# A change to a kernel

A Trainium2 kernel in raw Bass. Each change is traced through the code before it is run; then its result is given, and at the end why.

## The inputs

From the reference program:

~~~python
kernel_name = 'mk_adaln_d2_jaxref_r8_19e8a1'
~~~

The reference program's inputs, by name, type and shape:

~~~text
L0_attn_x: float32 [1, 2048, 128]
L0_attn_ln_w: float32 [4, 128]
L0_attn_ln_b: float32 [4, 128]
L0_attn_log_dt: float32 [4, 128]
L0_attn_A_re_log: float32 [4, 128, 32]
L0_attn_A_im: float32 [4, 128, 32]
L0_attn_C_re: float32 [4, 128, 32]
L0_attn_C_im: float32 [4, 128, 32]
L0_attn_D_skip: float32 [4, 128]
L0_attn_W_out: float32 [4, 256, 128]
L0_attn_b_out: float32 [4, 256]
L0_ffn_P_w: float32 [64, 128]
L0_ffn_U1: float32 [12, 64]
L0_ffn_U2: float32 [12, 64]
L0_ffn_U3: float32 [12, 64]
L0_ffn_W1: float32 [12, 512, 128]
L0_ffn_W2: float32 [12, 128, 512]
L0_ffn_b2: float32 [12, 128]
L0_c: float32 [1, 128]
L0_wmod: float32 [128, 768]
L1_attn_Wq: float32 [128, 128]
L1_attn_Wf: float32 [128, 128]
L1_attn_Wi: float32 [128, 128]
L1_attn_Wo: float32 [128, 128]
L1_ffn_wqkv: float32 [2, 128, 1536]
L1_ffn_q_scale: float32 [2, 64]
L1_ffn_k_scale: float32 [2, 64]
L1_ffn_wo: float32 [2, 512, 128]
L1_ffn_ln_g: float32 [2, 128]
L1_ffn_ln_b: float32 [2, 128]
L1_ffn_w1: float32 [2, 128, 682]
L1_ffn_b1: float32 [2, 682]
L1_ffn_w2: float32 [2, 341, 128]
L1_ffn_b2: float32 [2, 128]
L1_c: float32 [1, 128]
L1_wmod: float32 [128, 768]
~~~

## The kernel

This version passes the check below. Parts that the changes do not touch are left out, as marked.

~~~python
import math
from contextlib import ExitStack
import numpy as np
import concourse.bass as bass
from concourse import mybir
STAGE = "full"
F32 = mybir.dt.float32
F32R = mybir.dt.float32r
ALU = mybir.AluOpType
ACT = mybir.ActivationFunctionType
AX = mybir.AxisListType
P = 128
N_TOK = 2048
TILES = N_TOK // P
BLOCKS = N_TOK // 512
EPS_LN = 1e-5
S4_LAYERS = 4
MODES = 32
GROUPS = P // MODES
HG = P // GROUPS
CHUNK = 64
# ... lines 22 to 31 left out
PIECES = 4
PIECE = HG // PIECES
# ... lines 34 to 36 left out
AHEAD = 3
LIN_HEADS, LIN_DIM = 16, 8
DEPTH, HEADS, HEAD_DIM, WINDOW = 2, 8, 64, 64
FF = int(P * 4 * 2 / 3)
FF_CHUNKS = [(0, P), (P, P), (2 * P, FF - 2 * P)]
KEYS = WINDOW + P
QK_SCALE = 8.0
MASKED = -1e30
def rotary_tables():
    half = np.arange(0, HEAD_DIM, 2, dtype=np.float32)
    inv = (1.0 / 10000.0 ** (half / HEAD_DIM)).astype(np.float32)
    t = np.arange(N_TOK, dtype=np.float32)
    freqs = (t[:, None] * inv[None, :]).astype(np.float32).astype(np.float64)
    base = (half.astype(np.float64) + 0.4 * HEAD_DIM) / (1.4 * HEAD_DIM)
    power = (t.astype(np.float64) - N_TOK // 2) / float(WINDOW // 2)
    scale = base[None, :] ** power[:, None]
    cos, sin = np.cos(freqs), np.sin(freqs)
    two = lambda a, b: np.concatenate([a, b], axis=1).astype(np.float32)
# ... lines 55 to 63 left out
class Chain:
    def __init__(self, engine, semaphore):
        self.engine, self.semaphore = engine, semaphore
        self.n = self.base = self.seen = 0
    def mark(self, instruction):
        instruction.then_inc(self.semaphore, 1)
        self.seen += 1
        self.n = self.base + self.seen
    def wait(self):
        self.engine.wait_ge(self.semaphore, self.n)
# ... lines 74 to 78 left out
        self.base, self.seen = step * per_step + self.start, 0
        self.n = self.base
    def leave(self, steps):
        assert self.seen == self.per_step, (self.seen, self.per_step)
        self.n = self.base = self.start + steps * self.per_step
        self.seen = 0
def program(nc, dram, out, stage):
    ctx = ExitStack()
    with ctx:
        sems = {}
        def sem(name):
            if name not in sems:
                sems[name] = ctx.enter_context(nc.semaphore(name))
            return sems[name]
# ... lines 93 to 106 left out
        bank = [ctx.enter_context(nc.psum_tensor(f"bank{i}", [P, 512], F32)) for i in range(8)]
# ... lines 108 to 119 left out
        top = [0]
        def keep(*dims, parts=P):
            n = int(np.prod(dims))
            for start, end, tensor in stretches:
                if top[0] < end < top[0] + n:
                    top[0] = end
            at = top[0]
            top[0] += n
            return carve(at, *dims, parts=parts)
# ... lines 129 to 131 left out
        hT = keep(N_TOK)
# ... lines 133 to 136 left out
        mod = keep(12)
        one_plus = keep(12)
# ... lines 139 to 152 left out
        top[0] = phase_base = KEPT
# ... lines 154 to 163 left out
        z_tok = keep(TILES, P)
# ... lines 165 to 193 left out
        top[0] = phase_base
# ... lines 195 to 211 left out
        top[0] = at_shares
        moe_norm = keep(TILES, P)
# ... lines 214 to 220 left out
        top8 = keep(TILES * ROUTERS, 8)
# ... lines 222 to 241 stand in the diff
        wo_sb = keep(4, P)
        wf1_sb = keep(2 * FF)
        wf2_sb = keep(3, P)
        cols = keep(9)
        qk_rows = keep(4, HEAD_DIM)
        mask_sb = keep(KEYS)
        norms = keep(TILES, 2, HEADS)
        inv_norm = keep(TILES, 2, HEADS)
        row_max = keep(2, HEADS)
        row_scale = keep(2, HEADS)
# ... lines 252 to 258 stand in the diff
        v_tok = keep(TILES, 512)
        v_low = keep(TILES, 256, parts=HEAD_DIM)
        at_work = top[0]
        scaled = keep(4, TILES, HEAD_DIM)
        q_rot = keep(2, 512)
        k_rot = keep(2, 512)
        rot_tmp = keep(4, 512)
        squares = keep(4, 512)
        top[0] = at_work
        scores = keep(2 * HEADS, KEYS)
        probs_own = keep(2 * HEADS, P)
        probs_before = keep(2 * HEADS * WINDOW)
        probsT = keep(3 * 4, P)
        oT = keep(4, 512)
# ... lines 273 to 278 stand in the diff
        LN_A, LN_B, LN_C, LN_D = 0, 1 + S4_LAYERS, 2 + S4_LAYERS, 3 + S4_LAYERS
# ... lines 280 to 289 stand in the diff
                last.then_inc(sem("ln_tokens"), 1)
        def ln_pe_back(pe, n, normed):
            for b in range(BLOCKS):
                pe.wait_ge(sem("ln_normed" if b < 2 else "ln_normed_act"), going_back(n) * 2 + b % 2 + 1)
                for t in range(4):
                    c = 4 * b + t
                    last = nc.tensor.transpose(bank[4 + b][:, t * P:(t + 1) * P], normed[:, c, :], ident)
                last.then_inc(sem("ln_back"), 1)
        def ln_dve_stats(dve, n):
            for half in range(2):
# ... lines 300 to 304 left out
                dve.wait_ge(sem("ln_stats"), n * TILES + 8 * (half + 1))
# ... lines 306 to 312 stand in the diff
                for t in range(4):
                    c = 4 * b + t
                    last = nc.vector.tensor_scalar(normed[:, c, :], bank[b][:, t * P:(t + 1) * P],
# ... lines 316 to 321 stand in the diff
                tiles = slice(8 * half, 8 * half + 8)
                pool.wait_ge(sem("ln_aggr"), n * TILES + 8 * (half + 1))
                G_.tensor_tensor(var_eps[:, tiles], mean_var[:, tiles, 1], eps_col[:, tiles], ALU.add).then_inc(sem("ln_eps"), 1)
                if half and shared:
                    G_.tensor_tensor(neg_mean, mean_var[:, tiles, 0], neg_one, ALU.mult)
                pool.wait_ge(sem("ln_eps"), n * 2 + half + 1)
                G_.tensor_tensor(rstd[:, tiles], var_eps[:, tiles], neg_half[:, tiles], ALU.pow).then_inc(sem("ln_rstd"), 1)
# ... lines 329 to 335 stand in the diff
                    c = 4 * b + t
# ... lines 337 to 348 stand in the diff
            dve.wait_ge(sem("s4_exps"), G + 1)
# ... lines 350 to 352 left out
            V.tensor_tensor(mag, dta[:, 0, :].unsqueeze(2).to_broadcast([P, HG, NEAR]),
                            expo[:, 0:NEAR].unsqueeze(1).to_broadcast([P, HG, NEAR]), ALU.mult).then_inc(sem("s4_marg"), 1)
# ... lines 355 to 409 left out
        def s4_dve_layer(dve, chain, L, more):
# ... lines 411 to 463 left out
            for b in range(BLOCKS):
                dve.wait_ge(sem("s4_sig"), L * BLOCKS + b + 1)
                sl = slice(512 * b, 512 * b + 512)
                link(V.scalar_tensor_tensor(glu_sig[:, sl], bank[4 + 2 * (b % 2)][:, :], b_out[:, 0:1],
                                            glu_sig[:, sl], ALU.add, ALU.mult))
# ... lines 469 to 475 stand in the diff
                T.matmul(bank[4 + k][0:GROUPS, :], sel[:, 0, :], k_re[:, PIECE * k:PIECE * (k + 1), :], start=True, stop=False)
# ... lines 477 to 483 left out
            pe.sem_inc(sem("turn"), 1)
            for q in range(HG // 2):
# ... lines 486 to 489 left out
                pe.sem_inc(sem("turn"), 1)
# ... lines 491 to 517 left out
                    pe.wait_ge(sem("s4_h"), L * BLOCKS + b - 1)
# ... lines 519 to 522 left out
        def s4_act_magnitudes(act, G):
            A = nc.scalar
# ... lines 525 to 532 left out
        def s4_act_sines(act, G, which, done):
            A = nc.scalar
# ... lines 535 to 541 left out
        def s4_act_layer(act, L, more):
            A = nc.scalar
            if more:
                s4_act_magnitudes(act, L + 1)
            for k in range(PIECES):
                act.wait_ge(sem("s4_k_ps"), L * (PIECES + 1) + k + 1)
                src = bank[4 + k][0:GROUPS, :].rearrange("p (a b) -> p a b", a=PIECE)
# ... lines 549 to 608 left out
        def s4_sp_layer(sp, L, first, more):
            whole = (lambda x: x) if isinstance(L, int) else sp.snap
            one, rows, k_out = whole(L + 1), whole((L + 1) * (PIECES + 1)), whole(L * 16 + 16)
# ... lines 612 to 619 left out
                sp.wait_ge(sem("s4_h"), h)
# ... lines 621 to 626 left out
            for ri, src in ((0, pow_re), (1, pow_im)):
                for g in range(GROUPS):
                    at = CHUNK + MODES * ri
                    sp.dma_start(tp[at:at + MODES, HG * g:HG * (g + 1), :], src[32 * g:32 * g + 32]).then_inc(sem("s4_pow_moved"), 16)
            sp.wait_ge(sem("s4_k_rows"), rows)
# ... lines 632 to 635 left out
            for g in range(GROUPS):
                src = bass.AP(tensor=k_pad.tensor, offset=g * HG * 2 * CHUNK, ap=[[1, CHUNK], [2 * CHUNK, HG], [1, CHUNK]])
                sp.dma_start(tp[0:CHUNK, HG * g:HG * (g + 1), :], src).then_inc(sem("s4_toep_in"), 16)
            sp.wait_ge(sem("s4_u"), one)
            turn()
            for ri, src in ((0, u_re), (1, u_im)):
                for g in range(GROUPS):
                    at = CHUNK + MODES * ri
# ... lines 644 to 650 stand in the diff
            act.wait_ge(sem("moe_shifted"), 1)
            A.activation(weight, logit, ACT.Exp).then_inc(sem("moe_exp"), 1)
            act.wait_ge(sem("moe_w2_in"), 16)
            for e in range(EXPERTS):
                A.activation(w2_high_s[:, e], w2_low[:, e], ACT.Copy).then_inc(sem("moe_w2_high"), 1)
            def high(b, e):
                act.wait_ge(sem("moe_raw"), b * EXPERTS + e + 1)
                A.activation(x_high_s[:, e % AHEAD, :], x_low[:, e % AHEAD, :], ACT.Copy).then_inc(sem("moe_x_high"), 1)
            def block_of_tokens(b, more):
                for e in range(AHEAD, EXPERTS):
                    high(b, e)
                for m in range(HID_CHUNKS):
                    act.wait_ge(sem("moe_h"), b * HID_CHUNKS + m + 1)
                    A.activation(hid_low[:, m, :], bank[m][:, :], ACT.Gelu)
                    A.activation(hid_high_s[:, m, :], bank[m][:, :], ACT.Gelu).then_inc(sem("moe_hid_high"), 1)
                if more:
                    for e in range(AHEAD):
                        high(b + 1, e)
            for e in range(AHEAD):
                high(0, e)
            with act.Fori(0, BLOCKS - 1) as b:
                block_of_tokens(b, more=True)
# ... lines 673 to 679 stand in the diff
            groups = TILES * ROUTERS
# ... lines 681 to 697 left out
            V.tensor_tensor(g3(logit), g3(logit), top8[:, :, 0:1].to_broadcast(wide), ALU.subtract).then_inc(sem("moe_shifted"), 1)
# ... lines 699 to 702 left out
            link(V.tensor_tensor(above, above, equal, ALU.add))
            dve.wait_ge(sem("moe_exp"), 1)
            link(V.tensor_tensor(weight, weight, above, ALU.mult))
            link(V.tensor_reduce(total, g3(weight), AX.X, ALU.add))
            link(V.reciprocal(total, total))
            V.tensor_tensor(g3(weight), g3(weight), total.unsqueeze(2).to_broadcast(wide), ALU.mult).then_inc(sem("moe_weight"), 1)
# ... lines 709 to 723 stand in the diff
                V.tensor_tensor(x_low[:, e % AHEAD, :], hT[:, cols], share1[:, e, :], ALU.mult).then_inc(sem("moe_raw"), 1)
            def low(b, e):
                dve.wait_ge(sem("moe_x_high"), b * EXPERTS + e + 1)
                V.tensor_tensor(x_low_s[:, e % AHEAD, :], x_low[:, e % AHEAD, :], x_high_s[:, e % AHEAD, :],
                                ALU.subtract).then_inc(sem("moe_x_low"), 1)
            def block_of_tokens(b, more):
                for e in range(AHEAD, EXPERTS):
# ... lines 731 to 734 left out
                dve.sem_inc(sem("moe_share_free1"), 1)
# ... lines 736 to 739 left out
                dve.wait_ge(sem("moe_share_in2"), b * 16 + 16)
# ... lines 741 to 758 left out
                cols = slice(512 * b, 512 * b + 512) if isinstance(b, int) else bass.ts(b, 512)
# ... lines 760 to 769 left out
            chain.leave(BLOCKS - 1)
            block_of_tokens(BLOCKS - 1, more=False)
        def moe_pe(pe):
            T = nc.tensor
            pe.wait_ge(sem("x_s4"), BLOCKS)
            ln_pe_tokens(pe, xT)
# ... lines 776 to 782 stand in the diff
                pe.wait_ge(sem("moe_addr"), c // 4 + 1)
# ... lines 784 to 798 left out
            with pe.Fori(0, BLOCKS) as b:
                for e in range(EXPERTS):
                    pe.wait_ge(sem("moe_x_low"), b * EXPERTS + e + 1)
                    for m in range(HID_CHUNKS):
                        cols = slice(m * P, (m + 1) * P)
# ... lines 804 to 825 left out
                for e in range(2, EXPERTS):
                    pe.wait_ge(sem("moe_y_read"), b * EXPERTS + e + 1)
                    for m in range(HID_CHUNKS):
                        last = output(e, m)
# ... lines 830 to 836 stand in the diff
                    c, j = 2 * k + i // 2, i % 2
                    last = A.activation(soft[:, c, j, :], bank[k][:, i * P:(i + 1) * P], ACT.Exp,
                                        bias=neg_max[:, c, j:j + 1], accum_out=soft_sum[:, c, j:j + 1])
                last.then_inc(sem("gla_exp"), 1)
            for b in range(BLOCKS):
                act.wait_ge(sem("gla_T_ps"), 2 * b + 2)
                sl = slice(512 * b, 512 * b + 512)
                A.activation(keepT[:, sl], bank[2 * b % 8 + 1][:, :], ACT.Copy)
# ... lines 845 to 851 stand in the diff
                                bank[k][:, :].rearrange("p (i d) -> p i d", i=4), AX.X, ALU.max,
                                negate=True).then_inc(sem("gla_max"), 1)
            for k in range(8):
                dve.wait_ge(sem("gla_exp"), k + 1)
                two = slice(2 * k, 2 * k + 2)
                link(V.reciprocal(soft_sum[:, two, :], soft_sum[:, two, :]))
                link(V.tensor_scalar(soft_sum[:, two, 0:1], soft_sum[:, two, 0:1], LIN_DIM ** -0.5, None, ALU.mult))
# ... lines 859 to 861 left out
            for b in range(BLOCKS):
                dve.wait_ge(sem("gla_T_ps"), 2 * b + 1)
                V.tensor_copy(qT[:, 512 * b:512 * b + 512], bank[2 * b % 8][:, :]).then_inc(sem("gla_q"), 1)
            dve.wait_ge(sem("gla_k"), BLOCKS)
            for v in range(LIN_DIM):
                i = v % 2
                for b in range(BLOCKS):
                    dve.wait_ge(sem("gla_v_ps"), BLOCKS * v + b + 1)
                    sl = slice(512 * b, 512 * b + 512)
                    V.tensor_tensor(kv[i][:, sl], bank[b][:, :], kT[:, sl], ALU.mult).then_inc(sem("gla_kv"), 1)
# ... lines 872 to 874 left out
                V.tensor_tensor_scan(state[i], keepT, kv[i], 0.0, ALU.mult, ALU.add).then_inc(sem("gla_state"), 1)
            for b in range(BLOCKS):
                dve.wait_ge(sem("gla_o_ps"), b + 1)
                sl = slice(512 * b, 512 * b + 512)
                V.scalar_tensor_tensor(xT[:, sl], bank[4 + b][:, :], gate[:, 8:9], xT[:, sl], ALU.mult, ALU.add).then_inc(sem("gla_x"), 1)
        def gla_pe(pe):
            T = nc.tensor
            pe.wait_ge(sem("moe_x"), BLOCKS + 1)
# ... lines 883 to 889 stand in the diff
                    last.then_inc(sem("gla_logit_ps"), 1)
# ... lines 891 to 897 left out
            def values(v):
                for b in range(BLOCKS):
                    if v:
                        pe.wait_ge(sem("gla_kv"), BLOCKS * (v - 1) + b + 1)
                    T.matmul(bank[b][:, :], wi_sb[:, v, :], hT[:, 512 * b:512 * b + 512], start=True, stop=True).then_inc(sem("gla_v_ps"), 1)
# ... lines 903 to 905 left out
            for v in range(LIN_DIM):
# ... lines 907 to 909 left out
                for b in range(BLOCKS):
                    last = T.matmul(bank[4 + b][:, :], wo8_sb[:, v, :], read[v % 2][:, 512 * b:512 * b + 512],
                                    start=(v == 0), stop=(v == LIN_DIM - 1))
                    if v == LIN_DIM - 1:
                        last.then_inc(sem("gla_o_ps"), 1)
                if v < LIN_DIM - 1:
                    last.then_inc(sem("gla_read_used"), 1)
        PROJECTED = ((0, 1, 2), (3, 6, 7))
# ... lines 918 to 924 stand in the diff
                        q, k, v = PROJECTED[c % 2]
# ... lines 926 to 928 left out
                        A.activation(squares[:, 2 * (c % 2)], bank[q][:, :], ACT.Square).then_inc(sem("ff_sq"), 1)
                        A.activation(squares[:, 2 * (c % 2) + 1], bank[k][:, :], ACT.Square).then_inc(sem("ff_sq"), 1)
                    if c:
                        act.wait_ge(sem("ff_norm2"), L * TILES + c)
                        A.activation(norms[:, c - 1], norms[:, c - 1], ACT.Sqrt).then_inc(sem("ff_norm"), 1)
                    if c < TILES:
# ... lines 935 to 937 left out
                        A.activation(v_tok[:, c, :], bank[v][:, :], ACT.Copy).then_inc(sem("ff_v"), 1)
# ... lines 939 to 943 left out
                def exponentials(c):
                    act.wait_ge(sem("at_bias"), L * TILES + c + 1)
                    first = WINDOW if c == 0 else 0
                    for h in range(HEADS):
                        i = HEADS * (c % 2) + h
                        A.activation(scores[:, i, first:KEYS], scores[:, i, first:KEYS], ACT.Exp,
                                     scale=row_scale[:, c % 2, h:h + 1], bias=row_bias[:, c % 2, h:h + 1],
                                     accum_out=row_sum[:, c % 2, h:h + 1]).then_inc(sem("at_exp"), 1)
                exponentials(0)
                for c in range(TILES):
                    if c + 1 < TILES:
                        exponentials(c + 1)
                    act.wait_ge(sem("at_PT_ps"), L * 3 * TILES + 3 * c + 3)
                    A.activation(probsT[:, 4:8, :], bank[4][:, :].rearrange("p (a b) -> p a b", a=4), ACT.Copy).then_inc(sem("at_PT_act"), 1)
                    act.wait_ge(sem("at_o_ps"), L * TILES + c + 1)
                    if c % 4 == 0 and c:
# ... lines 960 to 970 stand in the diff
                        k = n * b + i
                        act.wait_ge(sem("ff_ag_ps"), L * n * BLOCKS + k + 1)
                        if b:
# ... lines 974 to 988 stand in the diff
                V.tensor_copy(sT[HEAD_DIM:P, 1:N_TOK], hT[HEAD_DIM:P, 0:N_TOK - 1]).then_inc(sem(name), 1)
            with dve.Fori(0, DEPTH) as L:
                chain.body(L, FF_DVE_LINKS)
                shift("ff_s")
                dve.wait_ge(sem("ff_tables"), L + 1)
                for c in range(TILES + 1):
                    i = c % 2
                    for j, dst in ((0, q_rot), (1, k_rot)):
                        if c < TILES:
# ... lines 998 to 1000 left out
                            src = bank[PROJECTED[i][j]]
                            row = scaled[:, 2 * j, c, :].unsqueeze(1).to_broadcast([P, HEADS, HEAD_DIM])
                            V.tensor_tensor(dst[:, i].rearrange("p (h d) -> p h d", h=HEADS),
                                            src[:, :].rearrange("p (h d) -> p h d", h=HEADS), row, ALU.mult)
                            row = scaled[:, 2 * j + 1, c, :].rearrange("p (s d) -> p s d", s=2).unsqueeze(1).to_broadcast([P, HEADS, 2, HEAD_DIM // 2])
                            V.tensor_tensor(rot_tmp[:, 2 * i + j].rearrange("p (h s d) -> p h s d", h=HEADS, s=2),
                                            src[:, :].rearrange("p (h s d) -> p h s d", h=HEADS, s=2)[:, :, ::-1, :],
                                            row, ALU.mult).then_inc(sem("ff_rot"), 1)
                        if j == 1 and c:
                            dve.wait_ge(sem("ff_norm"), L * TILES + c)
                            V.reciprocal(inv_norm[:, c - 1], norms[:, c - 1]).then_inc(sem("ff_inv"), 1)
# ... lines 1012 to 1016 left out
                dve.wait_ge(sem("ff_inv"), L * TILES + TILES)
                dve.sem_inc(sem("ff_wqkv_free"), 1)
                def masked(c, ks):
                    i = c % 2
                    first = WINDOW if c == 0 else 0
                    if c >= 2:
                        dve.wait_ge(sem("at_P"), L * TILES + c - 1)
# ... lines 1024 to 1030 left out
                def maxima(c):
                    i = c % 2
                    first = WINDOW if c == 0 else 0
# ... lines 1034 to 1040 left out
                        dve.wait_ge(sem("at_P"), L * TILES + c - 1)
                    V.reciprocal(row_inv[:, c % 2], row_sum[:, c % 2]).then_inc(sem("at_inv"), 1)
# ... lines 1043 to 1051 left out
                for c in range(TILES):
# ... lines 1053 to 1055 left out
                        dve.wait_ge(sem("at_PT_ps"), L * 3 * TILES + 3 * c + k + 1)
# ... lines 1057 to 1066 left out
                    V.tensor_copy(oT[HEAD_DIM:P, :, (c % 4) * P:(c % 4 + 1) * P],
                                  bank[7][HEAD_DIM:P, :].rearrange("p (j t) -> p j t", j=4)).then_inc(sem("at_o_odd"), 1)
                    if c % 4 == 0 and c:
                        attended(c // 4 - 1)
                attended(BLOCKS - 1)
                dve.wait_ge(sem("at_h"), L * BLOCKS + BLOCKS)
# ... lines 1073 to 1079 stand in the diff
                    sl = slice(512 * b, 512 * b + 512)
                    V.scalar_tensor_tensor(hT[:, sl], bank[4 + b % 2][:, :], cols[:, 6:7], hT[:, sl], ALU.add, ALU.add).then_inc(sem("ff_x"), 1)
                for b in range(BLOCKS):
                    for i, (at, size) in enumerate(FF_CHUNKS):
                        k = n * b + i
                        dve.wait_ge(sem("ff_gelu"), L * n * BLOCKS + k + 1)
                        V.scalar_tensor_tensor(ff_h[0:size, n * (b % 2) + i, :], bank[FF_BANKS[i][0]][0:size, :], cols[0:size, i:i + 1],
                                               ff_g[0:size, i, :], ALU.add, ALU.mult).then_inc(sem("ff_act"), 1)
# ... lines 1088 to 1091 left out
                dve.sem_inc(sem("ff_w_free"), 1)
            chain.leave(DEPTH)
            for b in range(BLOCKS):
                sl = slice(512 * b, 512 * b + 512)
                V.scalar_tensor_tensor(xT[:, sl], hT[:, sl], gate[:, 11:12], xT[:, sl], ALU.mult, ALU.add).then_inc(sem("x_ff"), 1)
        def ff_pe(pe):
            T = nc.tensor
# ... lines 1099 to 1105 stand in the diff
                def project(c):
                    q, k, v = PROJECTED[c % 2]
                    if c >= 2:
                        pe.wait_ge(sem("ff_rot"), L * 2 * TILES + 2 * (c - 1))
# ... lines 1110 to 1128 left out
                def score(c, ks):
                    first = WINDOW if c == 0 else 0
# ... lines 1131 to 1147 left out
                    last.then_inc(sem("at_PT_ps"), 1)
# ... lines 1149 to 1153 left out
                for c in range(TILES):
# ... lines 1155 to 1159 left out
                    pe.wait_ge(sem("at_P"), L * TILES + c + 1)
# ... lines 1161 to 1174 left out
                    for m in range(HEADS // 2):
# ... lines 1176 to 1181 left out
                        if c:
                            T.matmul(even, v_low[:, c - 1, HEAD_DIM * m:HEAD_DIM * (m + 1)], probsT[0:WINDOW, 8 + m, :], start=False, stop=True)
                            last = T.matmul(odd, v_tok[HEAD_DIM:P, c - 1, P * m + HEAD_DIM:P * (m + 1)], probsT[WINDOW:P, 8 + m, :], start=False, stop=True)
# ... lines 1185 to 1188 left out
                pe.wait_ge(sem("ff_s2"), L + 1)
# ... lines 1190 to 1196 stand in the diff
                        pe.wait_ge(sem("ff_x"), L * BLOCKS + b - 1)
                    for i, (at, size) in enumerate(FF_CHUNKS):
                        last = T.matmul(bank[4 + b % 2][:, :], wf2_sb[0:size, i, :], ff_h[0:size, n * (b % 2) + i, :],
# ... lines 1200 to 1210 stand in the diff
                        if b and i == 1:
# ... lines 1212 to 1215 left out
        def _(sp):
# ... lines 1217 to 1221 left out
            sp.dma_start(expo, dram["expo"].to_broadcast([P, N_EXP])).then_inc(sem("s4_consts_in"), 16)
# ... lines 1223 to 1229 left out
            if stage != "s4d":
                sp.wait_ge(sem("x_s4"), BLOCKS)
                for dst, name in ((pw_sb, "pw"), (u_sb, "u"), (b2_sb, "b2")):
                    sp.dma_start(dst, dram[name]).then_inc(sem("moe_consts_in"), 16)
# ... lines 1234 to 1238 left out
                with sp.Fori(0, BLOCKS) as b:
                    free = sp.snap(b + 1)
                    for r, (dst, name) in enumerate(((share1, "1"), (share2, "2"))):
# ... lines 1242 to 1254 stand in the diff
                    sp.wait_ge(sem("ff_wqkv_free"), one)
                    sp.sem_inc(sem("turn"), 1)
                    sp.dma_start(wqkv_sb, dram["wqkv"][L]).then_inc(sem("ff_wqkv_in"), 16)
                    sp.dma_start(qk_rows, dram["qk_rows"][L]).then_inc(sem("ff_wqkv_in"), 16)
                    sp.wait_ge(sem("ff_tables_free"), one)
                    sp.sem_inc(sem("turn"), 1)
                    sp.dma_start(scaled, dram["tables"]).then_inc(sem("ff_wqkv_in"), 16)
                    sp.wait_ge(sem("ff_w_free"), one)
                    sp.sem_inc(sem("turn"), 1)
                    for dst, name in ((wo_sb, "wo"), (wf1_sb, "wf1"), (wf2_sb, "wf2"), (cols, "cols")):
                        sp.dma_start(dst, dram[name][L]).then_inc(sem("ff_w_in"), 16)
            sp.wait_ge(sem("result"), BLOCKS)
            sp.dma_start(out.rearrange("o (c i) d -> i (o c) d", i=P), ff_norm).then_inc(sem("stored"), 16)
            sp.wait_ge(sem("stored"), 16)
        @block.gpsimd
        def _(pool):
# ... lines 1271 to 1288 left out
            ln_pool(pool, LN_S4 + S4_LAYERS - 1, shared=False)
            if stage != "s4d":
                ln_pool(pool, LN_B, shared=True)
                for w_high_s, w_low, w_low_s, n in ((w1_high_s, w1_low, w1_low_s, "1"), (w2_high_s, w2_low, w2_low_s, "2")):
                    for e in range(EXPERTS):
                        pool.wait_ge(sem(f"moe_w{n}_high"), e + 1)
# ... lines 1295 to 1300 stand in the diff
                    if v >= 2:
                        pool.wait_ge(sem("gla_read_used"), v - 1)
# ... lines 1303 to 1341 stand in the diff
            nc.scalar.activation(cond_sig, cond, ACT.Sigmoid).then_inc(sem("cond_sig"), 1)
            act.wait_ge(sem("mod_ready"), 1)
            s4_act_magnitudes(act, 0)
# ... lines 1345 to 1351 stand in the diff
            if stage != "s4d":
                moe_act(act)
            if stage not in ("s4d", "moe"):
                gla_act(act)
            if stage == "full":
                ff_act(act)
            for b in range(BLOCKS):
                act.wait_ge(sem("result_ps"), b + 1)
                nc.scalar.activation(ff_norm[:, 4 * b:4 * b + 4, :], bank[b][:, :].rearrange("p (a b) -> p a b", a=4), ACT.Copy).then_inc(sem("result"), 1)
        @block.vector
        def _(dve):
# ... lines 1363 to 1370 left out
            link(V.tensor_copy(mod, bank[7][:, 0:12]))
            V.tensor_scalar(mod_sign, mod, 0.0, 2.0, ALU.is_ge, ALU.mult)
            V.tensor_scalar(one_plus, mod, 1.0, None, ALU.add)
            link(V.scalar_tensor_tensor(mod_abs, mod, -1.0, mod, ALU.mult, ALU.max))
            link(V.tensor_scalar(mod_abs, mod_abs, 0.25, None, ALU.max))
# ... lines 1376 to 1382 stand in the diff
            with dve.Fori(0, S4_LAYERS - 1) as L:
                chain.body(L, S4_DVE_LINKS)
                s4_dve_layer(dve, chain, L, more=True)
            chain.leave(S4_LAYERS - 1)
            s4_dve_layer(dve, chain, S4_LAYERS - 1, more=False)
            dve.wait_ge(sem("s4_h"), S4_LAYERS * BLOCKS)
            for b in range(BLOCKS):
                sl = slice(512 * b, 512 * b + 512)
                V.scalar_tensor_tensor(xT[:, sl], hT[:, sl], gate[:, 2:3], xT[:, sl], ALU.mult, ALU.add).then_inc(sem("x_s4"), 1)
# ... lines 1392 to 1399 left out
        def _(pe):
# ... lines 1401 to 1410 left out
            pe.wait_ge(sem("mod_ready"), 1)
# ... lines 1412 to 1430 left out
def kernel(**inputs):
# ... lines 1432 to 1457 left out
    qk_rows = np.stack([qs, swap(qs), ks, swap(ks)], axis=1)
    b1 = arr("L1_ffn_b1")
    cols = np.zeros((DEPTH, P, 9), np.float32)
# ... lines 1461 to 1497 left out
~~~

## The check

Each version is built for the chip and then run in the instruction-level simulator with its race detector on. The run must end, and the outputs must be finite and agree with the reference within bounds. A version can fail by a data race, a semaphore race, a deadlock, NaN or inf, wrong values, a read of memory that it has not written, or a refusal by the build. The simulator fills memory that was never written with NaN and refuses most reads of bytes that still belong to an earlier tile.

## Change 1, to the kernel above

~~~diff
--- before.py
+++ after.py
@@ -222,20 +222,6 @@
         room = keep(TILES * ROUTERS)
         total = keep(TILES * ROUTERS)
         top[0] = phase_base
-        gla_norm = keep(TILES, P)
-        wqf_sb = keep(2 * P)
-        wi_sb = keep(LIN_DIM, P)
-        wo8_sb = keep(LIN_DIM, P)
-        soft = keep(TILES, 2, P)
-        neg_max = keep(TILES, 2)
-        soft_sum = keep(TILES, 2)
-        qT = keep(N_TOK)
-        keepT = keep(N_TOK)
-        kT = keep(N_TOK)
-        kv = [keep(N_TOK) for _ in range(2)]
-        state = [keep(N_TOK) for _ in range(2)]
-        read = [keep(N_TOK) for _ in range(2)]
-        top[0] = phase_base
         sT = keep(N_TOK)
         nT = sT
         wqkv_sb = keep(3 * HEADS * HEAD_DIM)
@@ -252,7 +238,7 @@
         row_bias = keep(2, HEADS)
         row_sum = keep(2, HEADS)
         row_inv = keep(2, HEADS)
-        at_heads = top[0]
+        after_weights = at_heads = top[0]
         qhT = keep(4, N_TOK)
         khT = keep(4, N_TOK)
         ff_norm = carve(at_heads, TILES, P)
@@ -273,6 +259,21 @@
         top[0] = at_work + 4 * TILES * HEAD_DIM
         ff_g = keep(3, 512)
         ff_h = keep(6, 512)
+        top[0] = after_weights
+        gla_norm = keep(TILES, P)
+        wqf_sb = keep(2 * P)
+        wi_sb = keep(LIN_DIM, P)
+        wo8_sb = keep(LIN_DIM, P)
+        soft = keep(TILES, 2, P)
+        neg_max = keep(TILES, 2)
+        soft_sum = keep(TILES, 2)
+        qT = keep(N_TOK)
+        keepT = keep(N_TOK)
+        kT = keep(N_TOK)
+        kv = [keep(N_TOK) for _ in range(2)]
+        state = [keep(N_TOK) for _ in range(2)]
+        read = [keep(N_TOK) for _ in range(2)]
+        assert top[0] <= at_work
         share_d = nc.dram_tensor("share_d", [ROUTERS * EXPERTS, N_TOK], F32, kind="Internal").ap()
         k_pad = nc.dram_tensor("k_pad", [P, 2 * CHUNK], F32, kind="Internal").ap()
         block = ctx.enter_context(nc.Block())
@@ -280,10 +281,10 @@
         LN_S4, LN_FF = 1, 4 + S4_LAYERS
         def going_back(n):
             return n if isinstance(n, int) and n == LN_A else n - S4_LAYERS
-        def ln_pe_tokens(pe, src, written=None, base=0):
+        def ln_pe_tokens(pe, src, written=None):
             for b in range(BLOCKS):
                 if written is not None:
-                    pe.wait_ge(sem(written), base + b + 1)
+                    written(b)
                 for t in range(4):
                     c = 4 * b + t
                     last = nc.tensor.transpose(bank[b][:, t * P:(t + 1) * P], src[:, c * P:(c + 1) * P], ident)
@@ -306,7 +307,7 @@
                 nc.vector.memset(turn_mark[:, half:half + 1], 0.0)
                 for c in range(8 * half, 8 * half + 8):
                     nc.vector.bn_aggr(mean_var[:, c, :], stats[:, c, :]).then_inc(sem("ln_aggr"), 1)
-        def ln_dve(dve, n, normed):
+        def ln_dve(dve, n, normed, dst, scale, bias):
             ln_dve_stats(dve, n)
             dve.wait_ge(sem("ln_rstd"), n * 2 + 1)
             for b in range(2):
@@ -316,6 +317,10 @@
                                                    mean_var[:, c, 0:1], rstd[:, c:c + 1],
                                                    ALU.subtract, ALU.mult)
                 last.then_inc(sem("ln_normed"), 1)
+            for b in range(2):
+                dve.wait_ge(sem("ln_back"), going_back(n) * BLOCKS + b + 1)
+                nc.vector.tensor_scalar(dst[:, 512 * b:512 * b + 512], bank[4 + b][:, :], scale, bias,
+                                        ALU.mult, ALU.add).then_inc(sem("ln_out_dve"), 1)
         def ln_pool(pool, n, shared):
             G_ = nc.gpsimd
             for half in range(2):
@@ -329,7 +334,7 @@
             if shared:
                 pool.wait_ge(sem("ln_rstd"), n * 2 + 2)
                 G_.tensor_tensor(shift, neg_mean, rstd[:, tiles], ALU.mult).then_inc(sem("ln_shift"), 1)
-        def ln_act_normalise(act, n, normed):
+        def ln_act(act, n, normed, dst, scale, bias):
             act.wait_ge(sem("ln_shift"), going_back(n) + 1)
             for b in (2, 3):
                 for t in range(4):
@@ -337,12 +342,13 @@
                     last = nc.scalar.activation(normed[:, c, :], bank[b][:, t * P:(t + 1) * P], ACT.Identity,
                                                 bias=shift[:, c - 8:c - 7], scale=rstd[:, c:c + 1])
                 last.then_inc(sem("ln_normed_act"), 1)
-        def ln_act(act, n, normed, out_name, dst, scale, bias):
-            ln_act_normalise(act, n, normed)
-            for b in range(BLOCKS):
+            for b in (2, 3):
                 act.wait_ge(sem("ln_back"), going_back(n) * BLOCKS + b + 1)
                 nc.scalar.activation(dst[:, 512 * b:512 * b + 512], bank[4 + b][:, :], ACT.Identity,
-                                     bias=bias, scale=scale).then_inc(sem(out_name), 1)
+                                     bias=bias, scale=scale).then_inc(sem("ln_out_act"), 1)
+        def ln_out(engine, n, blocks):
+            for b in blocks:
+                engine.wait_ge(sem("ln_out_dve" if b < 2 else "ln_out_act"), going_back(n) * 2 + b % 2 + 1)
         CLOSE, FAR = slice(0, NEAR), slice(NEAR, N_EXP)
         def s4_dve_angles(dve, G):
             V = nc.vector
@@ -469,7 +475,8 @@
                 V.tensor_tensor(hT[:, sl], hT[:, sl], glu_sig[:, sl], ALU.add).then_inc(sem("s4_h"), 1)
         def s4_pe_layer(pe, L, first):
             T = nc.tensor
-            ln_pe_tokens(pe, hT, "ln_out" if first else "s4_h", 0 if first else (L - 1) * BLOCKS)
+            ln_pe_tokens(pe, hT, (lambda b: ln_out(pe, LN_A, (b,))) if first else
+                         (lambda b: pe.wait_ge(sem("s4_h"), (L - 1) * BLOCKS + b + 1)))
             pe.wait_ge(sem("s4_k_re"), L + 1)
             pe.wait_ge(sem("s4_k_im"), L + 1)
             for k in range(PIECES):
@@ -644,7 +651,7 @@
                     sp.dma_start(zu[at:at + MODES, HG * g:HG * (g + 1), :], src[32 * g:32 * g + 32]).then_inc(sem("s4_u_moved"), 16)
         def moe_act(act):
             A = nc.scalar
-            ln_act(act, LN_B, moe_norm, "ln_out", hT, one_plus[:, 4:5], mod[:, 3:4])
+            ln_act(act, LN_B, moe_norm, hT, one_plus[:, 4:5], mod[:, 3:4])
             act.wait_ge(sem("moe_w1_in"), 16)
             for e in range(EXPERTS):
                 A.activation(w1_high_s[:, e, :], w1_low[:, e, :], ACT.Copy).then_inc(sem("moe_w1_high"), 1)
@@ -673,7 +680,7 @@
             block_of_tokens(BLOCKS - 1, more=False)
         def moe_dve(dve, link):
             V = nc.vector
-            ln_dve(dve, LN_B, moe_norm)
+            ln_dve(dve, LN_B, moe_norm, hT, one_plus[:, 4:5], mod[:, 3:4])
             link(V.memset(fresh, 1.0))
             g3 = lambda t: t.rearrange("p c (r e) -> p (c r) e", r=ROUTERS)
             flat = lambda t: t.rearrange("p c e -> p (c e)")
@@ -709,15 +716,15 @@
             for b in range(BLOCKS):
                 dve.wait_ge(sem("moe_wT_ps"), b + 1)
                 V.tensor_copy(weightT[:, 512 * b:512 * b + 512], bank[b][0:36, :]).then_inc(sem("moe_wT"), 1)
-            dve.wait_ge(sem("ln_out"), 2 * BLOCKS)
+            ln_out(dve, LN_B, range(BLOCKS))
         def moe_dve_blocks(dve, chain):
             V = nc.vector
             for name, n in (("moe_share_free1", 1), ("moe_share_free2", 1), ("moe_y_read", 2), ("moe_x", 1)):
                 dve.sem_inc(sem(name), n)
             def raw(b, e):
                 n = b * EXPERTS + e
-                if e == 0:
-                    dve.wait_ge(sem("moe_share_in1"), b * 16 + 16)
+                if e in (0, AHEAD):
+                    dve.wait_ge(sem("moe_share_in1" if e else "moe_share_in0"), b * 16 + 16)
                 if not isinstance(n, int) or n >= AHEAD:
                     dve.wait_ge(sem("moe_x_used"), n - AHEAD + 1)
                 cols = slice(512 * b, 512 * b + 512) if isinstance(b, int) else bass.ts(b, 512)
@@ -776,7 +783,7 @@
             ln_pe_back(pe, LN_B, moe_norm)
             pe.wait_ge(sem("moe_consts_in"), 48)
             for b in range(BLOCKS):
-                pe.wait_ge(sem("ln_out"), BLOCKS + b + 1)
+                ln_out(pe, LN_B, (b,))
                 T.matmul(bank[b][0:ADDR, :], pw_sb, hT[:, 512 * b:512 * b + 512], start=True, stop=True).then_inc(sem("moe_addr_ps"), 1)
             half = TILES // 2
             for c in range(TILES):
@@ -830,7 +837,7 @@
                     last.then_inc(sem("moe_y_ps"), 1)
         def gla_act(act):
             A = nc.scalar
-            ln_act(act, LN_C, gla_norm, "ln_out", hT, one_plus[:, 7:8], mod[:, 6:7])
+            ln_act(act, LN_C, gla_norm, hT, one_plus[:, 7:8], mod[:, 6:7])
             for k in range(8):
                 act.wait_ge(sem("gla_max"), k + 1)
                 for i in range(4):
@@ -845,7 +852,9 @@
                 A.activation(kT[:, sl], bank[2 * b % 8 + 1][:, :], ACT.Copy, scale=-1.0, bias=1.0).then_inc(sem("gla_k"), 1)
         def gla_dve(dve, link):
             V = nc.vector
-            ln_dve(dve, LN_C, gla_norm)
+            for name in ("ff_wqkv_free", "ff_w_free", "ff_tables_free"):
+                dve.sem_inc(sem(name), 1)
+            ln_dve(dve, LN_C, gla_norm, hT, one_plus[:, 7:8], mod[:, 6:7])
             for k in range(8):
                 dve.wait_ge(sem("gla_logit_ps"), k + 1)
                 V.tensor_reduce(neg_max[:, 2 * k:2 * k + 2, :].rearrange("p c j -> p (c j)"),
@@ -883,7 +892,7 @@
             ln_pe_tokens(pe, xT)
             ln_pe_back(pe, LN_C, gla_norm)
             pe.wait_ge(sem("gla_w_in"), 48)
-            pe.wait_ge(sem("ln_out"), 3 * BLOCKS)
+            ln_out(pe, LN_C, range(BLOCKS))
             for c in range(TILES):
                 last = T.matmul(bank[c // 2][:, 256 * (c % 2):256 * (c % 2) + 256], hT[:, c * P:(c + 1) * P], wqf_sb, start=True, stop=True)
                 if c % 2:
@@ -918,7 +927,7 @@
         FF_BANKS = ((0, 1), (2, 3), (6, 7))
         def ff_act(act):
             A = nc.scalar
-            ln_act(act, LN_D, ff_norm, "ln_out", hT, one_plus[:, 10:11], mod[:, 9:10])
+            ln_act(act, LN_D, ff_norm, hT, one_plus[:, 10:11], mod[:, 9:10])
             with act.Fori(0, DEPTH) as L:
                 for c in range(TILES + 1):
                     if c < TILES:
@@ -960,11 +969,7 @@
                         act.wait_ge(sem("at_wo_ps"), L * BLOCKS + c // 4)
                     A.activation(oT[0:HEAD_DIM, :, (c % 4) * P:(c % 4 + 1) * P], bank[6][0:HEAD_DIM, :].rearrange("p (j t) -> p j t", j=4),
                                  ACT.Copy).then_inc(sem("at_o_even"), 1)
-                ln_act_normalise(act, LN_FF + L, ff_norm)
-                for b in range(BLOCKS):
-                    act.wait_ge(sem("ln_back"), (LN_FF - S4_LAYERS) * BLOCKS + L * BLOCKS + b + 1)
-                    A.activation(nT[:, 512 * b:512 * b + 512], bank[4 + b][:, :], ACT.Identity, bias=cols[:, 8:9],
-                                 scale=cols[:, 7:8]).then_inc(sem("ff_nT"), 1)
+                ln_act(act, LN_FF + L, ff_norm, nT, cols[:, 7:8], cols[:, 8:9])
                 n = len(FF_CHUNKS)
                 for b in range(BLOCKS):
                     for i, (at, size) in enumerate(FF_CHUNKS):
@@ -974,15 +979,44 @@
                             act.wait_ge(sem("ff_act"), L * n * BLOCKS + k - n + 1)
                         A.activation(ff_g[0:size, i, :], bank[FF_BANKS[i][1]][0:size, :], ACT.Gelu,
                                      bias=cols[0:size, 3 + i:4 + i]).then_inc(sem("ff_gelu"), 1)
+        def ff_pool_tables(pool, L):
+            pool.wait_ge(sem("ff_wqkv_in"), L * 48 + 48)
+            for i in range(4):
+                row = qk_rows[:, i, :].unsqueeze(1).to_broadcast([P, TILES, HEAD_DIM])
+                last = nc.gpsimd.tensor_tensor(scaled[:, i], scaled[:, i], row, ALU.mult)
+            last.then_inc(sem("ff_tables"), 1)
+        def ff_pool_layer(pool, chain, L):
+            for c in range(TILES + 1):
+                if c:
+                    pool.wait_ge(sem("ff_inv"), L * TILES + c)
+                    chain.wait()
+                    k8 = k_rot[:, (c - 1) % 2].rearrange("p (h d) -> p h d", h=HEADS)
+                    nc.gpsimd.tensor_tensor(k8, k8, inv_norm[:, c - 1, 1, :].unsqueeze(2).to_broadcast([P, HEADS, HEAD_DIM]),
+                                            ALU.mult).then_inc(sem("ff_k"), 1)
+                if c < TILES:
+                    i = c % 2
+                    pool.wait_ge(sem("ff_rot"), L * 2 * TILES + 2 * c + 1)
+                    nc.gpsimd.tensor_tensor(q_rot[:, i], q_rot[:, i], rot_tmp[:, 2 * i], ALU.add).then_inc(sem("ff_q"), 1)
+                    pool.wait_ge(sem("ff_rot"), L * 2 * TILES + 2 * c + 2)
+                    chain.mark(nc.gpsimd.tensor_tensor(k_rot[:, i], k_rot[:, i], rot_tmp[:, 2 * i + 1], ALU.add))
+            for c in range(TILES):
+                pool.wait_ge(sem("at_inv"), L * TILES + c + 1)
+                if c >= 2:
+                    pool.wait_ge(sem("at_PT_ps"), L * 3 * TILES + 3 * (c - 1))
+                two = slice(HEADS * (c % 2), HEADS * (c % 2 + 1))
+                inv = lambda n: row_inv[:, c % 2].unsqueeze(2).to_broadcast([P, HEADS, n])
+                if c:
+                    nc.gpsimd.tensor_tensor(probs_before.rearrange("p (h j) -> p h j", j=WINDOW)[:, two],
+                                            scores[:, two, 0:WINDOW], inv(WINDOW), ALU.mult)
+                nc.gpsimd.tensor_tensor(probs_own[:, two], scores[:, two, WINDOW:KEYS], inv(P),
+                                        ALU.mult).then_inc(sem("at_P"), 1)
+            ln_pool(pool, LN_FF + L, shared=True)
         def ff_dve(dve, chain):
             V = nc.vector
             link = chain.link
-            ln_dve(dve, LN_D, ff_norm)
+            ln_dve(dve, LN_D, ff_norm, hT, one_plus[:, 10:11], mod[:, 9:10])
             dve.wait_ge(sem("ff_consts_in"), 16)
-            dve.wait_ge(sem("ln_out"), 4 * BLOCKS)
-            dve.sem_inc(sem("ff_wqkv_free"), 1)
-            dve.sem_inc(sem("ff_w_free"), 1)
-            dve.sem_inc(sem("ff_tables_free"), 1)
+            ln_out(dve, LN_D, range(BLOCKS))
             def shift(name):
                 V.memset(sT[HEAD_DIM:P, 0:1], 0.0)
                 V.tensor_copy(sT[0:HEAD_DIM, :], hT[0:HEAD_DIM, :])
@@ -1073,7 +1107,7 @@
                 dve.wait_ge(sem("at_o_even"), L * TILES + TILES)
                 dve.sem_inc(sem("ff_tables_free"), 1)
                 shift("ff_s2")
-                ln_dve(dve, LN_FF + L, ff_norm)
+                ln_dve(dve, LN_FF + L, ff_norm, nT, cols[:, 7:8], cols[:, 8:9])
                 n = len(FF_CHUNKS)
                 def fed(b):
                     dve.wait_ge(sem("ff_y_ps"), L * BLOCKS + b + 1)
@@ -1099,7 +1133,7 @@
             pe.wait_ge(sem("gla_x"), BLOCKS)
             ln_pe_tokens(pe, xT)
             ln_pe_back(pe, LN_D, ff_norm)
-            pe.wait_ge(sem("ln_out"), 4 * BLOCKS)
+            ln_out(pe, LN_D, range(BLOCKS))
             with pe.Fori(0, DEPTH) as L:
                 pe.wait_ge(sem("ff_s"), L + 1)
                 pe.wait_ge(sem("ff_wqkv_in"), L * 48 + 48)
@@ -1190,7 +1224,6 @@
                 ln_pe_tokens(pe, sT)
                 ln_pe_back(pe, LN_FF + L, ff_norm)
                 n = len(FF_CHUNKS)
-                pe.wait_ge(sem("ff_nT"), L * BLOCKS + BLOCKS)
                 def feed(b):
                     pe.wait_ge(sem("ff_act"), L * n * BLOCKS + n * (b + 1))
                     if b >= 2:
@@ -1200,11 +1233,14 @@
                                         start=(i == 0), stop=(i == n - 1))
                     last.then_inc(sem("ff_y_ps"), 1)
                 for b in range(BLOCKS):
+                    ln_out(pe, LN_FF + L, (b,))
                     rhs = nT[:, 512 * b:512 * b + 512]
                     for i, (at, size) in enumerate(FF_CHUNKS):
                         a_bank, g_bank = FF_BANKS[i]
                         if b:
                             pe.wait_ge(sem("ff_act"), L * n * BLOCKS + n * (b - 1) + i + 1)
+                        elif i == 2:
+                            ln_out(pe, LN_FF + L, (2, 3))
                         T.matmul(bank[g_bank][0:size, :], wf1_sb[:, FF + at:FF + at + size], rhs, start=True, stop=True)
                         T.matmul(bank[a_bank][0:size, :], wf1_sb[:, at:at + size], rhs,
                                  start=True, stop=True).then_inc(sem("ff_ag_ps"), 1)
@@ -1242,13 +1278,16 @@
                         sp.wait_ge(sem("moe_share_free" + name), free)
                         sp.sem_inc(sem("turn"), 1)
                         rows = share_d[(r + 1) * EXPERTS:(r + 2) * EXPERTS, bass.ts(b, 512)]
-                        sp.dma_start(dst, rows.partition_broadcast(P)).then_inc(sem("moe_share_in" + name), 16)
+                        if r == 0:
+                            sp.dma_start(dst[:, 0:AHEAD], rows[0:AHEAD].partition_broadcast(P)).then_inc(sem("moe_share_in0"), 16)
+                            sp.dma_start(dst[:, AHEAD:], rows[AHEAD:].partition_broadcast(P)).then_inc(sem("moe_share_in1"), 16)
+                        else:
+                            sp.dma_start(dst, rows.partition_broadcast(P)).then_inc(sem("moe_share_in2"), 16)
             if stage not in ("s4d", "moe"):
                 sp.wait_ge(sem("moe_x"), BLOCKS + 1)
                 for dst, name in ((wqf_sb, "wqf"), (wi_sb, "wi"), (wo8_sb, "wo8")):
                     sp.dma_start(dst, dram[name]).then_inc(sem("gla_w_in"), 16)
             if stage == "full":
-                sp.wait_ge(sem("gla_x"), BLOCKS)
                 sp.dma_start(mask_sb, dram["mask"]).then_inc(sem("ff_consts_in"), 16)
                 with sp.Fori(0, DEPTH) as L:
                     one = sp.snap(L + 1)
@@ -1295,6 +1334,8 @@
                         nc.gpsimd.tensor_tensor(w_low_s[:, e], w_low[:, e], w_high_s[:, e], ALU.subtract).then_inc(sem(f"moe_w{n}_low"), 1)
             if stage not in ("s4d", "moe"):
                 ln_pool(pool, LN_C, shared=True)
+                if stage == "full":
+                    ff_pool_tables(pool, 0)
                 for v in range(LIN_DIM):
                     i = v % 2
                     pool.wait_ge(sem("gla_state"), v + 1)
@@ -1303,39 +1344,12 @@
                     nc.gpsimd.tensor_tensor(read[i], state[i], qT, ALU.mult).then_inc(sem("gla_read"), 1)
             if stage == "full":
                 ln_pool(pool, LN_D, shared=True)
-                with pool.Fori(0, DEPTH) as L:
+                with pool.Fori(0, DEPTH - 1) as L:
                     chain.body(L, TILES)
-                    pool.wait_ge(sem("ff_wqkv_in"), L * 48 + 48)
-                    for i in range(4):
-                        row = qk_rows[:, i, :].unsqueeze(1).to_broadcast([P, TILES, HEAD_DIM])
-                        last = nc.gpsimd.tensor_tensor(scaled[:, i], scaled[:, i], row, ALU.mult)
-                    last.then_inc(sem("ff_tables"), 1)
-                    for c in range(TILES + 1):
-                        if c:
-                            pool.wait_ge(sem("ff_inv"), L * TILES + c)
-                            chain.wait()
-                            k8 = k_rot[:, (c - 1) % 2].rearrange("p (h d) -> p h d", h=HEADS)
-                            nc.gpsimd.tensor_tensor(k8, k8, inv_norm[:, c - 1, 1, :].unsqueeze(2).to_broadcast([P, HEADS, HEAD_DIM]),
-                                                    ALU.mult).then_inc(sem("ff_k"), 1)
-                        if c < TILES:
-                            i = c % 2
-                            pool.wait_ge(sem("ff_rot"), L * 2 * TILES + 2 * c + 1)
-                            nc.gpsimd.tensor_tensor(q_rot[:, i], q_rot[:, i], rot_tmp[:, 2 * i], ALU.add).then_inc(sem("ff_q"), 1)
-                            pool.wait_ge(sem("ff_rot"), L * 2 * TILES + 2 * c + 2)
-                            chain.mark(nc.gpsimd.tensor_tensor(k_rot[:, i], k_rot[:, i], rot_tmp[:, 2 * i + 1], ALU.add))
-                    for c in range(TILES):
-                        pool.wait_ge(sem("at_inv"), L * TILES + c + 1)
-                        if c >= 2:
-                            pool.wait_ge(sem("at_PT_ps"), L * 3 * TILES + 3 * (c - 1))
-                        two = slice(HEADS * (c % 2), HEADS * (c % 2 + 1))
-                        inv = lambda n: row_inv[:, c % 2].unsqueeze(2).to_broadcast([P, HEADS, n])
-                        if c:
-                            nc.gpsimd.tensor_tensor(probs_before.rearrange("p (h j) -> p h j", j=WINDOW)[:, two],
-                                                    scores[:, two, 0:WINDOW], inv(WINDOW), ALU.mult)
-                        nc.gpsimd.tensor_tensor(probs_own[:, two], scores[:, two, WINDOW:KEYS], inv(P),
-                                                ALU.mult).then_inc(sem("at_P"), 1)
-                    ln_pool(pool, LN_FF + L, shared=True)
-                chain.leave(DEPTH)
+                    ff_pool_layer(pool, chain, L)
+                    ff_pool_tables(pool, L + 1)
+                chain.leave(DEPTH - 1)
+                ff_pool_layer(pool, chain, DEPTH - 1)
         @block.scalar
         def _(act):
             act.wait_ge(sem("consts_in"), 48)
@@ -1345,7 +1359,7 @@
             s4_act_decay(act, 0)
             s4_act_sines(act, 0, CLOSE, "s4_sin")
             s4_act_sines(act, 0, FAR, "s4_sin_far")
-            ln_act(act, LN_A, z_tok, "ln_out", hT, one_plus[:, 1:2], mod[:, 0:1])
+            ln_act(act, LN_A, z_tok, hT, one_plus[:, 1:2], mod[:, 0:1])
             with act.Fori(0, S4_LAYERS - 1) as L:
                 s4_act_layer(act, L, more=True)
             s4_act_layer(act, S4_LAYERS - 1, more=False)
@@ -1376,7 +1390,8 @@
             V.scalar_tensor_tensor(gate, mod_sign, -1.0, mod_abs, ALU.add, ALU.mult).then_inc(sem("mod_ready"), 1)
             dve.wait_ge(sem("s4_zero_out"), 16)
             dve.wait_ge(sem("s4_consts_in"), 32)
-            ln_dve(dve, LN_A, z_tok)
+            dve.wait_ge(sem("mod_ready"), 1)
+            ln_dve(dve, LN_A, z_tok, hT, one_plus[:, 1:2], mod[:, 0:1])
             s4_dve_angles(dve, 0)
             s4_dve_reduce(dve, chain, 0)
             s4_dve_powers(dve, chain, 0)
~~~

### Trace

1. Hunks in order.
- Layout: `gla_*` buffers leave `phase_base` and start at `after_weights = at_heads`, with `assert top[0] <= at_work`.
- `ln_pe_tokens`: `written` becomes a callable.
- `ln_dve`: adds output of blocks 0, 1 from banks 4, 5 with `ln_out_dve`. `ln_act` keeps blocks 2, 3 from banks 6, 7 with `ln_out_act`. `ln_out` waits on them.
- `s4_pe_layer`, `moe_*`, `gla_*`, `ff_*`: callers switch names; `ff_nT` disappears.
- `raw`: waits `moe_share_in0` at e=0 and `moe_share_in1` at e=AHEAD; SP splits the share1 DMA.
- `gla_dve`: the three `ff_*_free` increments move to its start; SP drops its `gla_x` wait.
- Pool: `ff_pool_tables(0)` moves into gla; the FF loop is peeled to `DEPTH - 1` plus one layer.
- DVE at LN_A: adds a `mod_ready` wait.

2. Layout in words from `at_heads`. The gla side is 2048 + 256 + 1024 + 1024 + 4096 + 32 + 32 + 3·2048 + 6·2048 = 26944. The FF side up to `at_work` is 8192 + 8192 + 16·512 + 16·256 = 28672. Without skips at `stretches` there are 1728 words to spare. `keep` can skip to a stretch end, and the stretch sizes are left out, so a skip could consume that margin. The assert would then stop the build. The peak does not grow, because gla ends below `at_work`. This remains a small residual risk.

3. Do the early FF loads hit live bytes? SP passes `moe_x >= BLOCKS + 1`: DVE gives 1 initially and one per block, so 5 means the last MoE block is complete. MoE matmuls, gelus, splits and share loads all feed that block. SP then writes `mask_sb`, `wqkv_sb`, `qk_rows`, `wo_sb`, `wf1_sb`, `wf2_sb` and `cols`, all below `at_heads`, and `scaled` at `at_work`. Gla occupies only the range between, by the assert. `sT` is not a DMA target. So the dropped `gla_x` wait protected bytes that gla no longer uses.

4. Gla buffers over MoE bytes: `gla_norm` is first written by DVE after `ln_rstd`, which follows `ln_aggr`, `ln_stats` and PE transposes behind `moe_x`. ACT writes its half after `ln_shift`, in the same chain. The gla weights come behind SP's own `moe_x` wait. `ff_norm` now aliases `gla_norm`; PE read the latter in LN_C, before the LN_D transposes. `qhT`, `khT`, `v_tok` and `v_low` alias the other gla buffers, but their producers sit behind PE's `gla_x` wait, and every gla result feeds that output.

5. Semaphore counts of the LN output. `going_back` gives LN_A 0, LN_B 1, LN_C 2, LN_D 3, LN_FF+L 4 and 5. Each LN adds 2 to either semaphore. LN_B: b=0 waits dve 3, b=1 dve 4, b=2 act 3, b=3 act 4. LN_FF+1: b=0 waits dve 11, b=3 act 12. Totals of 12 agree. Each semaphore has one incrementing engine, so a wait cannot be met by another's increment.

6. Does the new DVE wait on `ln_back` close a cycle? PE's back loop waits `ln_normed` for b=0, which DVE has already incremented, and likewise b=1. Only b=2, 3 wait on ACT. At LN_A, ACT runs the sines, which need `s4_dve_angles`, before `ln_act`. DVE needs only `ln_back` 1 and 2, then proceeds to the angles, so ACT is released. Some PE lines around LN_A are left out, but the printed back loop gives b=0, 1 without ACT.

7. Operands of the new `tensor_scalar`: one PSUM input, fp32 output to SBUF, [P, 1] scalars. This is legal on VectorE. `one_plus` and `mod` at LN_A are DVE's own writes, and the Trainium skill's vector page warns that a same-engine read after write needs a semaphore. `dve.wait_ge(sem("mod_ready"), 1)` closes it: the increment is on `gate`, queued after both. `cols` in FF: DVE reads it after `ln_back`, where PE has consumed `wo_sb`; PE's `ff_w_in` wait is in a left-out line, and the attention output depends on it. The old ACT read used the same chain.

8. PSUM reuse after the split. The FF loop's b=0 uses banks 0, 1 at i=0, 2, 3 at i=1 and 6, 7 at i=2. Banks 0 to 3 were read by normalisation, covered by `ln_normed` and `ln_normed_act` before the transposes. Banks 6, 7 are read by ACT for the output: `elif i == 2: ln_out(pe, LN_FF + L, (2, 3))` precedes that write. Banks 4, 5 are taken by `feed`, first at b=1 after `ln_out` for b=0 and 1. In LN_B the address matmuls touch banks 0 to 3 behind each `ln_out`; LN_C and LN_D wait for all four blocks. In `s4_pe_layer` the four token waits precede bank 4.

9. SBUF hazards on outputs. `nT = sT`: DVE overwrites columns 0..1023 after `ln_back`, and PE issued all reads of `sT` in `ln_pe_tokens` earlier and completes matmuls in order. DVE reads of `hT` after LN_B and LN_D sit behind `ln_out(dve, ..., range(BLOCKS))`. The next `shift` overwrites `sT` after PE's last ag matmul via `ff_gelu`. Nothing open here.

10. Share split. b=0: raw(0,0) waits in0 ≥ 16 and reads rows 0..2; raw(0,3) waits in1 ≥ 16 for the rest. b=1: in0 ≥ 32, then in1 ≥ 32. b=3: 64 and 64, matching four iterations. Shapes are [P, 3, 512] and the remainder on both sides. Refill b+1 needs free1 ≥ b+2, given only after block b's last raw, so neither wait can see a later fill.

11. Tables. Pool waits `ff_wqkv_in >= 48`: wqkv, qk_rows and scaled give 3·16, freed by DVE's increments at the start of `gla_dve`, before any wait on pool. So pool reaches the gla v loop. Layer 1: the Fori body with L=0 calls tables(1), waiting 96. SP needs wqkv_free ≥ 2 and tables_free ≥ 2, both given by DVE in layer 0 before its final FF part, which needs nothing more from pool. Does the early multiply hit `ff_g`? `ff_g` starts at `at_work` + 4096, exactly after `scaled` (4·16·64 = 4096). The attention buffers there are finished, as the SP load requires.

12. Peeled pool chain: body(L, TILES) sees 16 marks, tables add none, and `leave(1)` sets base to start + 16. Layer 1 marks reach base + 16. `ff_inv`, `ff_rot`, `at_inv` and `at_PT_ps` use L=1 as an integer. `ln_pool` gets 9. `ff_tables` reaches 1 and 2, as DVE waits.

13. Weighing: no unordered access or miscount emerges. The riskiest new access is PE's write to banks 6 and 7 under ACT's output read, closed by `elif i == 2: ln_out(pe, LN_FF + L, (2, 3))`. The space assert with unseen `stretches` is the main remainder. The forecast is a pass.

Verdict before the run: it passes the check (chance of passing: 88 in 100).

### Result

The version passed the check.

## Why change 1 passed

A near version failed with a data race:

~~~text
PsumBankConflict: PSUM bank conflict (core 0): PE WRITE(bank6) and the earlier Activation READ(bank6) both use PSUM bank 6, partitions 0-31, and nothing orders them: the earlier instruction is Activation instruction #631 and engine PE is only synchronized with Activation instructions through #630.
Prior Instruction I-1938 : ACT Activation wait:S[ln_back]>=R[Activation_tmp_1935] out=[dt.float32@main_set+1024:[[32768, 128], [1, 512]]] in=[dt.float32@bank6_set:[[512, 128], [1, 512]], dt.float32@main_set+5170:[[32768, 128], [1, 1]], dt.float32@main_set+5169:[[32768, 128], [1, 1]], 0] func=ActivationFunctionType.Identity  update:S[ln_out_act]++1
[cut]
~~~

From that version to this one:

~~~diff
--- before.py
+++ after.py
@@ -1240,4 +1240,6 @@
                         if b:
                             pe.wait_ge(sem("ff_act"), L * n * BLOCKS + n * (b - 1) + i + 1)
+                        elif i == 2:
+                            ln_out(pe, LN_FF + L, (2, 3))
                         T.matmul(bank[g_bank][0:size, :], wf1_sb[:, FF + at:FF + at + size], rhs, start=True, stop=True)
                         T.matmul(bank[a_bank][0:size, :], wf1_sb[:, at:at + size], rhs,
~~~

The easiest place to break was PE's first pass of the FF loop. Before the change, `pe.wait_ge(sem("ff_nT"), L * BLOCKS + BLOCKS)` held every FF matmul until all four output reads of banks 4 to 7 were done. That wait is removed, and `ln_out(pe, LN_FF + L, (b,))` covers only the block about to be used.

At b=0, chunk i=2 takes `FF_BANKS[2]` = (6, 7). ACT still reads banks 6 and 7 for output blocks 2 and 3, and PE would wait for those only at b=2 and b=3. `elif i == 2:` with `ln_out(pe, LN_FF + L, (2, 3))` waits for `ln_out_act` to reach 9 and 10 in layer 0, and 11 and 12 in layer 1.

The near version lacks exactly those two lines. Its message names ACT's Identity read of bank6, which updates `ln_out_act`, and a PE write that nothing orders after it. The PE instruction is not printed; it is likely the i=2 `a_bank` matmul.

The deciding rule is in the message and on the Trainium skill's PSUM page: two engines' accesses to one bank and quadrant must be ordered. Banks 4 and 5 are retaken by `feed` no earlier than b=1, after the waits for blocks 0 and 1.

The trace in hindsight. Step 8 decided it: it placed i=2 of b=0 on banks 6 and 7 and closed that with the line the near version lacks.

Step 11 is false in "which needs nothing more from pool". After `dve.sem_inc(sem("ff_tables_free"), 1)` DVE runs `ln_dve(dve, LN_FF + L, ...)`, which waits on `ln_rstd` from Pool. There is still no cycle, because `ff_pool_layer` issues `ln_pool` before `ff_pool_tables(pool, L + 1)` waits.

The pass settles step 2's doubt: `assert top[0] <= at_work` held despite the left-out `stretches`. Step 7 rested on a left-out `ff_w_in` wait and step 6 partly on left-out PE lines; no race or deadlock was reported there. Chip behaviour is not run.

To carry over. When one wait for all output blocks is split into waits per block, list for each early matmul the PSUM banks it writes as well as the SBUF columns it reads, and check that the readers of those banks are waited for.
